# Relative-position attention, then six windowed-attention and gated feed-forward layers

A Trainium2 kernel in raw Bass, and a series of changes to it. Each change is traced through the code, then its result is given.

The kernel applies relative-position attention to eight sequences of 512 tokens and then runs six layers of windowed attention and a gated feed-forward block on a state kept in SBUF. Each engine runs its own instruction stream, and inside a layer `attention` calls `slot` once per 128-token tile and twice more to drain the pipeline, with `ages` selecting which pipeline stages of the current and the two preceding tiles run. The tensor engine works in the eight banks of `PS`; the scalar, vector and pool engines evacuate, rope, scale and split operands into high and low parts for three-matmul products. Semaphores order the engines, and most waits inside `slot` take their count from the tile number through `at`. Counters that look back before the first tile start with a credit of four tiles.

## The inputs

The reference program's inputs, by name, type and shape:

~~~text
L0_attn_x: float32 [8, 512, 128]
L0_attn_W_q: float32 [128, 128]
L0_attn_b_q: float32 [128]
L0_attn_W_k: float32 [128, 128]
L0_attn_b_k: float32 [128]
L0_attn_W_v: float32 [128, 128]
L0_attn_b_v: float32 [128]
L0_attn_W_o: float32 [128, 128]
L0_attn_b_o: float32 [128]
L0_attn_rel_k_table: float32 [5, 8]
L0_attn_rel_v_table: float32 [5, 8]
L0_ffn_Wqkv: float32 [6, 128, 3072]
L0_ffn_q_scale: float32 [6, 64]
L0_ffn_k_scale: float32 [6, 64]
L0_ffn_Wo: float32 [6, 1024, 128]
L0_ffn_ln_g: float32 [6, 128]
L0_ffn_ln_b: float32 [6, 128]
L0_ffn_W1: float32 [6, 128, 682]
L0_ffn_b1: float32 [6, 682]
L0_ffn_W2: float32 [6, 341, 128]
L0_ffn_b2: float32 [6, 128]
~~~

## The kernel

This version passes the check below. Parts that the changes do not touch are left out, as marked.

~~~python
from contextlib import ExitStack
import numpy as np
import concourse.bass as bass
from concourse import mybir
from concourse.alu_op_type import AluOpType as ALU
F32 = mybir.dt.float32
F32R = mybir.dt.float32r
BF16 = mybir.dt.bfloat16
I32 = mybir.dt.int32
ACT = mybir.ActivationFunctionType
X = mybir.AxisListType.X
P = 128
B, N, D = 8, 512, 128
TPS = N // P
H = 16
HA = D // H
HB = 64
INNER = H * HB
W = 32
NW = P // W
PAIRS = H // 2
LAYERS = 6
FF = int(D * 4 * 2 / 3)
FC = [(0, 128), (128, 128), (256, FF - 256)]
MASKED = -1.0e30
SCALE_A = float(np.float32(1.0) / np.sqrt(np.float32(HA)))
RSQRT_SEED = float(0x5F3759DF)
HB1 = HB + 1
C_ID = 0
C_ROPE = C_ID + P
C_MQ = C_ROPE + 4 * TPS * HB
C_MQ0 = C_MQ + 2 * W
C_FAR = C_MQ0 + 2 * W
C_NEAR = C_FAR + P + 1
C_PART = C_NEAR + H
NCONST = C_PART + 4
# ... lines 37 to 67 left out
def bc(ap, where, n):
    ap = ap.unsqueeze(where)
    return ap.broadcast_to([n if i == where else m for i, m in enumerate(ap.shape)])
def rsqrt_steps(eng, sem, count, y, x, half_x, tmp, steps=3):
    def step(instruction):
        nonlocal count
        count = count + 1
        instruction.then_inc(sem, 1)
# ... lines 76 to 87 left out
    def step(instruction):
        nonlocal count
        count = count + 1
        instruction.then_inc(sem, 1)
# ... lines 92 to 101 left out
RSQRT_OPS = 3 + 3 * 3
def norm_and_constants(nc, x, const, state, rank, eps, load_next):
    with ExitStack() as ctx:
        sb = lambda n, s, d=F32: ctx.enter_context(nc.sbuf_tensor(n, s, d))
        sem = lambda n: ctx.enter_context(nc.semaphore(n))
        NT = B * TPS
# ... lines 108 to 119 left out
        def _(sp):
            for s in range(B):
                sp.dma_start(state[:, s, :, :], x[s].rearrange("(t p) d -> p t d", p=P)).then_inc(x_in[s], 16)
            sp.dma_start(rank["const"][:], const).then_inc(const_in, 16)
            load_next(sp)
        @block.gpsimd
        def _(pool):
            pool.memset(rank["mean_w"][:], 1.0 / D).then_inc(const_made, 1)
            pool.wait_ge(const_in, 16)
            pool.tensor_copy(rank["id_bf"][:], rank["const"][:, C_ID:C_ID + P]).then_inc(const_made, 1)
            pool.tensor_copy(rank["mask_bf"][:], rank["const"][:, C_MQ:C_NEAR]).then_inc(const_made, 1)
            pool.wait_ge(const_made, 3)
# ... lines 132 to 150 left out
def relative_attention(nc, x, const, Wq, bq, Wk, bk, Wv, bv, Wo, bo, rel_k, rel_v, state, total, rank):
    with ExitStack() as ctx:
        sb = lambda n, s, d=F32: ctx.enter_context(nc.sbuf_tensor(n, s, d))
        sem = lambda n: ctx.enter_context(nc.semaphore(n))
        G = 4
        NG = H // G
# ... lines 157 to 191 left out
        S = ctx.enter_context(nc.psum_tensor("a_S", [P, 4, 512], F32))
        PT = ctx.enter_context(nc.psum_tensor("a_PT", [P, 2, 512], F32))
        O = ctx.enter_context(nc.psum_tensor("a_O", [P, NG, P], F32))
        M = ctx.enter_context(nc.psum_tensor("a_M", [P, 512], F32))
        SUMS, TURNED, Y = slice(0, 9 * H), slice(160, 160 + P), slice(288, 288 + D)
# ... lines 197 to 247 left out
        NPAIR = TPS * PAIRS
        def region(qt):
            return (0, P, 1) if qt == 0 else (P * qt - 1, P + 1, 0)
        @block.sync
        def _(sp):
            def load_xa(s):
                sp.dma_start(xa[:], normed[:, bass.ds(s, 1), :, :].rearrange("p a t d -> p (a t) d")).then_inc(xa_in, 16)
            def load_xo(s):
                sp.dma_start(xo[:], x[bass.ds(s, 1), :, :].rearrange("a (t p) d -> p (a t) d", p=P)).then_inc(xo_in, 16)
# ... lines 257 to 263 left out
        PAR = 16 * (4 * (2 + 3 * G) + 3 + 1 + 4 + 2)
# ... lines 265 to 298 left out
            def near_products(s, qt):
                if qt >= 2:
                    pe.wait_ge(near_ready, 6 * (s * TPS + qt - 1))
                pe.matmul(S[:, 2 + qt % 2, 0:3 * D], xT[:, 1 + P * qt:1 + P * (qt + 1)], w_all[:], start=True, stop=True)
                pe.matmul(PT[:, qt % 2, 0:2 * D], xT[:, P * qt:P * (qt + 1)], w_all[:, D:3 * D],
                          start=True, stop=True).then_inc(near_mm, 1)
# ... lines 305 to 343 left out
            def turn_sums(s, qt):
                u = s * TPS + qt
                pe.wait_ge(sums_out, u + 1)
                pe.wait_ge(seq_done, u + 1)
                keep = ident.rearrange("p (h c) -> p h c", h=G)[:, :, 0:HA + 1]
                for g in range(NG):
                    last = pe.matmul(M[:, 36 * g:36 * (g + 1)], sumsT[:, g, :], keep, start=True, stop=True,
                                     skip_group_check=True)
                last.then_inc(sums_turned, 1)
            def turn_output(s, qt):
                pe.wait_ge(fin, 4 * (s * TPS + qt) + 4)
                pe.transpose(M[:, TURNED], on[:], ident).then_inc(on_T, 1)
            def project_output(s, qt):
                pe.wait_ge(oT_ready, s * TPS + qt + 1)
                pe.matmul(M[:, Y], oT[:], wo[:], start=True, stop=True).then_inc(y_mm, 1)
# ... lines 359 to 409 left out
            def turn_output(s, qt):
                act.wait_ge(on_T, s * TPS + qt + 1)
                act.activation(oT[:], M[:, TURNED], ACT.Copy).then_inc(oT_ready, 1)
            def copy_sums(s, qt):
                act.wait_ge(summed, s * NPAIR + (qt + 1) * PAIRS)
                act.activation(sumsT[:], O[:], ACT.Copy).then_inc(sums_out, 1)
# ... lines 416 to 450 left out
        def _(dve):
# ... lines 452 to 475 left out
            def add_output(s, qt):
                dve.wait_ge(y_mm, s * TPS + qt + 1)
                if qt == 0:
                    dve.wait_ge(bias_made, 8 + 1 + s)
                dve.tensor_tensor(total[:, bass.ds(s, 1), qt, :], M[:, Y].unsqueeze(1),
                                  xo[:, qt, :].unsqueeze(1), ALU.add).then_inc(seq_done, 1)
# ... lines 482 to 493 left out
            def join_parts(s, c):
                i, g = divmod(c, NG)
                dve.wait_ge(split_ready, 2 * (2 * NG * s + c + 1))
                dve.scalar_tensor_tensor(qkT[:, i, g, :], high[:, c % 2, :].bitcast(F32), part[:, 2 + i:3 + i], lowT[:, c % 2, :],
                                         ALU.mult, ALU.add).then_inc(qkT_ready, 1)
            dve.memset(rden[:], 0.0).then_inc(seq_done, 1)
            with dve.Fori(0, B) as s:
# ... lines 501 to 504 left out
                for i in range(2):
                    dve.wait_ge(prods, 2 * s + i + 1)
                    dve.tensor_reduce(s01[:, i, :, :], prod[:, i, :, :].rearrange("p t (h d) -> p t h d", h=H),
                                      X, ALU.add).then_inc(s01_ready, 1)
                dve.wait_ge(s01_ready, 2 * s + 2)
                dve.tensor_tensor(s01[:, 1, 0, :], s01[:, 1, 0, :], near_mask, ALU.add).then_inc(sm_ready, 1)
                dve.wait_ge(sm_ready, 3 * s + 1)
                dve.tensor_tensor(sm[:], s01[:, 0, :, :], s01[:, 1, :, :], ALU.max).then_inc(sm_ready, 1)
                dve.wait_ge(sm_ready, 3 * s + 2)
                dve.tensor_scalar(sm[:], sm[:], -SCALE_A, None, ALU.mult).then_inc(sm_ready, 1)
                dve.wait_ge(sm_ready, 3 * s + 3)
                maxima(s, 0)
                for n in range(NPAIR):
# ... lines 518 to 529 left out
                    if at == PAIRS - 1:
                        dve.wait_ge(nm_ready, s * NPAIR + n + 1)
                        for i in range(2):
                            dve.scalar_tensor_tensor(d01[:, i, :], s01[:, i, qt, :], SCALE_A, nm[:, qt % 2, :],
                                                     ALU.mult, ALU.add).then_inc(d01_ready, 1)
                normalize(s, TPS - 1)
                add_output(s, TPS - 1)
            dve.wait_ge(seq_done, B * TPS + 1)
            dve.wait_ge(state_made, B)
def windowed_layers(nc, Wqkv, qs, ks, Wout, ln_g, ln_b, W1, b1, W2, b2, state, total, rank, out):
    with ExitStack() as ctx:
        sb = lambda n, s, d=F32: ctx.enter_context(nc.sbuf_tensor(n, s, d))
        sem = lambda n: ctx.enter_context(nc.semaphore(n))
        w_hi, w_lo = sb("w_hi", [P, 3 * INNER], F32R), sb("w_lo", [P, 3 * INNER], F32R)
        w_out = sb("w_out", [P, PAIRS, D])
        qk_scale = sb("qk_scale", [P, 4, HB])
        rope = sb("rope", [P, 4, TPS, HB])
        w1_raw = sb("w1_raw", [P, 2 * FF])
        w1_hi, w1_lo = sb("w1_hi", [P, 2 * FF], F32R), sb("w1_lo", [P, 2 * FF], F32R)
        w2 = sb("w2", [P, 3, D])
        b1c = sb("b1c", [P, 2, 3])
        gbc = sb("gbc", [P, 2])
        b2c = sb("b2c", [P, 1])
        xh, xl = sb("xh", [P, N], F32R), sb("xl", [P, N], F32R)
        sq = sb("sq", [P, 2, INNER])
        t1 = sb("t1", [P, 2, 2, INNER])
        w_raw = t1[:].rearrange("p a b n -> p (a b n)")[:, 0:3 * INNER]
        t2 = sb("t2", [P, 2, INNER])
        ss = sb("ss", [P, 2 * H])
        rn = sb("rn", [P, 2 * H])
        halves3 = sb("halves3", [P, 2 * H])
        half_ss, rn_tmp = sb("half_ss", [P, 2 * H]), sb("rn_tmp", [P, 2 * H])
        qT = sb("qT", [P, PAIRS, P])
        kT = sb("kT", [P, 2, PAIRS, W + P])
        va = sb("va", [P, 2, 2, PAIRS, HB1])
        vs = sb("vs", [P, 2, 3, PAIRS, HB1])
        m = sb("m", [P, 2, PAIRS])
        shared = sb("shared", [P, 3, INNER])
        e = shared[:, 0, :].rearrange("p (j r k) -> p j r k", j=PAIRS, r=2)
        pw = shared[:, 1, :].rearrange("p (j r k) -> p j r k", j=PAIRS, r=2)
        pT = shared[:, 2, :].rearrange("p (j q) -> p j q", j=PAIRS)
        hT = shared[:].rearrange("p a (b n) -> p (a b) n", b=2).rearrange("p (a j) n -> p a j n", a=2)
        rden = sb("rden", [P, 2, PAIRS])
        on = sb("on", [P, PAIRS, 2, HB])
# ... lines 574 to 582 left out
        PS = ctx.enter_context(nc.psum_tensor("PS", [P, 8, 512], F32))
# ... lines 584 to 586 left out
        RN_OPS = RSQRT_OPS + 1
        FIRST_STEPS, MORE_STEPS = 1, 2
        RN_FIRST, RN_MORE = 1 + 3 + 3 * FIRST_STEPS, 4 * MORE_STEPS
        CREDIT = 4
        FFW_IN = 16 * (1 + 3 * 3 + 2 + 1)
        VS_IN = 16 * 8
        def placed(par, w):
            return ((0, None, 1, 2), (0, 1, 2, None))[par][w]
# ... lines 595 to 625 left out
        sqf_made, var_mm, f_chain, rb_mm = sem("sqf_made"), sem("var_mm"), sem("f_chain"), sem("rb_mm")
        xn_made, fh_made, fl_made = sem("xn_made"), sem("fh_made"), sem("fl_made")
        g_mm, a_mm = sem("g_mm"), sem("a_mm")
        gel_made, h_made = sem("gel_made"), sem("h_made")
        y2_mm = sem("y2_mm")
        ffn_done = sem("ffn_done")
        out_mm, totaled = sem("out_mm"), sem("totaled")
        block = ctx.enter_context(nc.Block())
        def attention(eng, lay, slot):
            for t in range(TPS):
                slot(lay, 0, t, range(min(t + 1, 3)))
            with eng.Fori(1, B - 1) as s:
                for t in range(TPS):
                    slot(lay, s, t, range(3))
            for t in range(TPS):
                slot(lay, B - 1, t, range(3))
            for t in range(2):
                slot(lay, B, t, range(t + 1, 3))
        def at(T, back, n, i):
            return n * (T - back + CREDIT) + i
        def next_half(s, t):
            if t == 0:
                return s, 1
            if t == 2 and not (isinstance(s, int) and s == B - 1):
                return s + 1, 0
            return None
        def half_source(s, half, rows):
            first = N // 2 * half + (1 if rows.start == 0 else 0)
            return state[rows, bass.ds(s, 1), first:first + N // 2].rearrange("p a n -> p (a n)")
        def halves(lay, s, half):
            return 2 * (lay * B + s) + half
        def half_free(eng, lay, s, half):
            eng.wait_ge(v_mm, 2 * (lay * (B * TPS) + s * TPS + 2 * half - 2 + CREDIT))
        def number(lay, s, t):
            return lay * (B * TPS) + s * TPS + t
        def before(s, t, n=1):
            return (s, t - n) if t >= n else (s - 1, t - n + TPS)
        def split_rest(eng, lay, s, half):
            half_free(eng, lay, s, half)
            eng.wait_ge(ffn_done, lay * B + s + 1)
            eng.wait_ge(xh_made, 2 * halves(lay, s, half) + 2)
            cols = slice(N // 2 * half, N // 2 * (half + 1))
            for n, rows in enumerate((slice(0, 64), slice(64, P))):
                if n:
                    eng.wait_ge(xl_made, 2 * halves(lay, s, half) + 1)
                eng.tensor_tensor(xl[rows, cols], half_source(s, half, rows), xh[rows, cols].bitcast(F32),
                                  ALU.subtract).then_inc(xl_made, 1)
        def feed_forward(eng, step):
            with eng.Fori(0, B // 2 - 1) as i:
                step(i, i + 1)
            step(B // 2 - 1, None)
        @block.sync
        def _(sp):
            def load_attention(lay):
                sp.dma_start(w_raw, Wqkv[bass.ds(lay, 1), :, :].rearrange("a c n -> (a c) n")).then_inc(raw_in, 16)
                sp.dma_start(w_out[:], Wout[bass.ds(lay, 1), :, :].rearrange("a (j p) d -> p (a j) d", p=P)).then_inc(wout_in, 16)
                for i, v in enumerate((qs, ks)):
                    v = v[bass.ds(lay, 1), :]
                    wide = v.broadcast_to([P, HB])
                    sp.dma_start(qk_scale[:, 2 * i, :], wide).then_inc(scale_in, 16)
                    sp.dma_start(qk_scale[:, 2 * i + 1, 0:32], wide[:, 32:64]).then_inc(scale_in, 16)
                    sp.dma_start(qk_scale[:, 2 * i + 1, 32:64], wide[:, 0:32]).then_inc(scale_in, 16)
# ... lines 688 to 700 left out
            def layer(lay, prefetch):
                def slot(lay, s, t, ages):
                    T = number(lay, s, t)
                    sm, tm = before(s, t)
                    if 1 in ages:
                        sp.wait_ge(v_made, at(T, 1, 2, 2))
                        sp.wait_ge(pv_mm, at(T, 3, 2, 2))
                        now, last = tm % 2, 1 - tm % 2
                        for par in range(2):
                            r = 2 * W * par
                            for to, tile, row, n in [(r, last, P - W, W)] + [(r + W, now, 0, W)]:
                                sp.dma_start(vs[to:to + n, now, 0, :, :], va[row:row + n, tile, par, :, :]).then_inc(vs_in[now], 16)
                            for w in range(1, NW):
                                k = placed(par, w)
                                if k is not None:
                                    sp.dma_start(vs[r:r + 2 * W, now, k, :, :],
                                                 va[W * (w - 1):W * (w + 1), now, par, :, :]).then_inc(vs_in[now], 16)
                    if isinstance(s, int) and (s, t) == (0, 2):
                        sp.wait_ge(ffn_done, lay * B + B)
                        load_ffn(lay)
# ... lines 721 to 734 left out
        def _(pool):
            pool.memset(zeros[:], 0.0).then_inc(made, 1)
            pool.memset(va[:], 1.0).then_inc(made, 1)
            pool.memset(fsf[:, :, 0:1], 0.0).then_inc(made, 1)
            pool.memset(kT[:], 0.0).then_inc(made, 1)
            pool.memset(b1c[:], 0.0).then_inc(made, 1)
            pool.memset(halves3[:], 1.5).then_inc(made, 1)
            pool.wait_ge(made, 6)
            def layer(lay):
                pool.wait_ge(scale_in, 96 * lay + 96)
                pool.wait_ge(attn_done, lay * (B * TPS) + TPS)
                for i in range(4):
                    pool.tensor_tensor(rope[:, i, :, :],
                                       rank["const"][:, C_ROPE + i * TPS * HB:C_ROPE + (i + 1) * TPS * HB].rearrange("p (t d) -> p t d", t=TPS),
                                       bc(qk_scale[:, i, :], 1, TPS), ALU.mult).then_inc(rope_made, 1)
                def slot(lay, s, t, ages):
                    T = number(lay, s, t)
                    mine = t1[:, t % 2, :, :]
                    def add(i, roped, done):
                        pool.wait_ge(roped, at(T, 0, 2, 2))
                        pool.tensor_tensor(mine[:, i, :], mine[:, i, :], t2[:, i, :], ALU.add).then_inc(done, 1)
                    def scale(i, added, done):
                        pool.wait_ge(added, at(T, 0, 1, 1))
                        h = mine[:, i, :].rearrange("p (h d) -> p h d", h=H)
                        pool.tensor_tensor(h, h, bc(rn[:, H * i:H * (i + 1)], 2, HB), ALU.mult).then_inc(done, 1)
                    if 0 in ages:
                        add(1, rk_made, addk_made)
                    if 1 in ages:
                        pool.wait_ge(kT_made, at(T, 2, 2, 2))
                        pool.wait_ge(s_mm, at(T, 3, 1, 1))
                        pool.sem_inc(carry_begun, 1)
                        pool.tensor_copy(kT[:, 1 - t % 2, :, 0:W], kT[:, t % 2, :, P:P + W]).then_inc(carried, 1)
                    if 0 in ages:
                        add(0, rq_made, addq_made)
                        pool.wait_ge(rn_chain, RN_FIRST * (T + 1))
                        rsqrt_refine(pool, rn_more, RN_MORE * T, rn[:], half_ss[:], rn_tmp[:], halves3[:], MORE_STEPS)
                        pool.wait_ge(rn_more, RN_MORE * (T + 1))
                        scale(1, addk_made, kn_made)
                        new = next_half(s, t)
                        if new is not None:
                            pool.wait_ge(kn_made, at(T, 0, 1, 1))
                            split_rest(pool, lay, *new)
                            pool.wait_ge(xl_made, 2 * halves(lay, *new) + 2)
                        scale(0, addq_made, qn_made)
                attention(pool, lay, slot)
                def norm(i):
                    for a in range(2):
                        pool.wait_ge(cen_made, lay * B + i * 2 + a + 3)
                        pool.tensor_tensor(sqf[:, a, :], cen[:, a, :], cen[:, a, :], ALU.mult).then_inc(sqf_made, 1)
                def step(old, new):
                    if new is not None:
                        norm(new)
# ... lines 787 to 791 left out
        def _(pe):
            def split_matmul(out, hi, lo, w_hi, w_lo):
                pe.matmul(out, hi, w_hi, start=True, stop=False)
                pe.matmul(out, lo, w_hi, start=False, stop=False)
                return pe.matmul(out, hi, w_lo, start=False, stop=True)
            def project(i, c, bank, t, done):
                cols = slice(INNER * i + 512 * c, INNER * i + 512 * (c + 1))
                split_matmul(PS[:, bank, :], xh[:, P * t:P * (t + 1)], xl[:, P * t:P * (t + 1)],
                             w_hi[:, cols], w_lo[:, cols]).then_inc(done, 1)
            def turn(bank, source, done):
                for j in range(4):
                    last = pe.transpose(PS[:, bank, P * j:P * (j + 1)], source(j), ident)
                last.then_inc(done, 1)
            def score_pairs(t, pairs):
                for pair in pairs:
                    for w in range(NW):
                        for par in range(2):
                            rows = slice(HB * par, HB * (par + 1))
                            last = pe.matmul(PS[W * w:W * (w + 1), 2 + par, 2 * W * pair:2 * W * (pair + 1)],
                                             qT[rows, pair, W * w:W * (w + 1)],
                                             kT[rows, t % 2, pair, W * w:W * (w + 2)],
                                             start=False, stop=True, skip_group_check=True)
                return last
# ... lines 815 to 825 left out
            def slot(lay, s, t, ages):
                T = number(lay, s, t)
# ... lines 828 to 860 left out
                if mix:
# ... lines 862 to 866 left out
                    if project_new:
                        pe.wait_ge(sqk_made, at(T, 0, 2, 2))
                        pe.wait_ge(rk_made, at(T, 0, 2, 2))
                    pe.wait_ge(pT_made, at(T, 2, 2, 2))
                    pe.sem_inc(pv_begun, 1)
# ... lines 872 to 883 left out
                if score:
                    pe.wait_ge(qn_made, at(T, 1, 1, 1))
                    for c in range(2):
                        if project_new:
                            pe.wait_ge(sqq_made, at(T, 0, 2, c + 1))
                            pe.wait_ge(rq_made, at(T, 0, 2, c + 1))
                        turn(6 + c, lambda j: roped(0)(4 * c + j), qt_mm)
                if mix:
                    pe.wait_ge(oT_made, at(T, 2, 2, 2))
                    for pair in range(PAIRS):
                        last = pe.matmul(PS[:, 1, 0:P], w_out[:, pair, :], oT[:, pair, :],
                                         start=(pair == 0), stop=(pair == PAIRS - 1))
                    last.then_inc(y_mm, 1)
                if score:
                    pe.wait_ge(carried, at(T, 1, 1, 1))
                    for c in range(2):
                        pe.wait_ge(qT_made, at(T, 1, 2, c + 1))
                        pe.wait_ge(kT_made, at(T, 1, 2, c + 1))
                        pe.sem_inc(s_begun, 1)
                        last = score_pairs(tile1, range(4 * c, 4 * (c + 1)))
                    last.then_inc(s_mm, 1)
                if project_new:
                    for c in range(2):
                        project(2, c, 4 + c, t, v_mm)
                if list(ages) == [1, 2]:
                    for a in range(2):
                        mean(lay, 0, a, 6 + a)
                if list(ages) == [2]:
                    for a in range(2):
                        variance(lay, 0, a, 6)
            def mean(lay, i, a, bank):
                pe.wait_ge(fsf_made, 2 * (lay * B + i * 2 + a) + 2)
                pe.matmul(PS[:, bank, :], mean_w[:], fsf[:, a, 0:N], start=True, stop=True).then_inc(mean_mm, 1)
            def variance(lay, i, a, bank):
                pe.wait_ge(sqf_made, lay * B + i * 2 + a + 1)
                for t in range(TPS):
                    last = pe.matmul(PS[:, bank, TPS * a + t:TPS * a + t + 1], sqf[:, a, P * t:P * (t + 1)], mean_w[:, 0:1],
                                     start=True, stop=True, skip_group_check=True)
                last.then_inc(var_mm, 1)
            def spread(lay, i, a, bank):
                pe.wait_ge(f_chain, (lay * (B // 2) + i + 1) * RN_OPS)
                for t in range(TPS):
                    last = pe.matmul(PS[:, bank, P * t:P * (t + 1)], rstd[:, TPS * a + t:TPS * a + t + 1].broadcast_to([P, P]),
                                     ident, start=True, stop=True, skip_group_check=True)
                last.then_inc(rb_mm, 1)
            def feed(lay):
                def hidden(i, a, j):
                    U = lay * B + i * 2 + a
# ... lines 932 to 934 left out
                    for k, (sem_read, done) in enumerate(((gel_made, g_mm), (h_made, a_mm))):
                        bank = 2 + (6 * a + 2 * j + k) % 4
                        pe.wait_ge(sem_read, 3 * U + j + 1)
                        cols = slice(FF * (1 - k) + o, FF * (1 - k) + o + w)
                        split_matmul(PS[0:w, bank, :], w1_hi[:, cols], w1_lo[:, cols], fh[:, a, :], fl[:, a, :]).then_inc(done, 1)
                def output(i, a):
                    U = lay * B + i * 2 + a
                    pe.wait_ge(ffn_done, U + B - 1)
                    pe.wait_ge(h_made, 3 * U + 5)
                    for j, (o, w) in enumerate(FC):
                        last = pe.matmul(PS[:, (0, 6)[a], :], w2[0:w, j, :], hT[0:w, a, j, :], start=(j == 0), stop=(j == 2))
                    last.then_inc(y2_mm, 1)
                def step(old, new):
                    def both(stage, banks):
                        if new is not None:
                            for a in range(2):
                                stage(lay, new, a, banks[a])
# ... lines 952 to 961 left out
                    both(spread, (1, 7))
                    output(old, 1)
                pe.wait_ge(attn_done, lay * (B * TPS) + B * TPS + TPS)
                pe.wait_ge(hi1_made, lay + 1)
                pe.wait_ge(lo1_made, lay + 1)
                pe.wait_ge(ffw_in, FFW_IN * lay + FFW_IN)
                for a in range(2):
                    spread(lay, 0, a, (1, 7)[a])
                feed_forward(pe, step)
            pe.wait_ge(made, 6)
            with pe.Fori(0, LAYERS) as lay:
                pe.wait_ge(ffn_done, lay * B + B)
                pe.wait_ge(wout_in, 16 * lay + 16)
                attention(pe, lay, slot)
                feed(lay)
            for s in range(B):
                pe.wait_ge(ffn_done, LAYERS * B + s + 1)
                if s >= 4:
                    pe.wait_ge(totaled, s - 3)
# ... lines 981 to 984 left out
        def _(act):
            copy = lambda o, i: act.activation(o, i, ACT.Copy)
            def shift(lay, i):
                for a in range(2):
                    act.wait_ge(cen_made, lay * B + i * 2 + a + 1)
                    now = state[:, bass.ds(i * 2 + a, 1), 1:N + 1].rearrange("p a n -> p (a n)")
                    copy(fsf[0:64, a, 0:N], now[0:64]).then_inc(fsf_made, 1)
                    copy(fsf[64:P, a, 1:N + 1], now[64:P]).then_inc(fsf_made, 1)
            def split_half(lay, s, half):
                half_free(act, lay, s, half)
                act.wait_ge(ffn_done, lay * B + s + 1)
                act.wait_ge(xl_made, 2 * halves(lay, s, half))
                cols = slice(N // 2 * half, N // 2 * (half + 1))
                for rows in (slice(0, 64), slice(64, P)):
                    copy(xh[rows, cols], half_source(s, half, rows)).then_inc(xh_made, 1)
            def slot(lay, s, t, ages):
                T = number(lay, s, t)
                p = t % 2
                def weigh(c):
                    act.wait_ge(pt_mm, at(T, 3, 2, c + 1))
                    act.wait_ge(e_made, at(T, 2, 2, c + 1))
                    act.activation(pw[:, 4 * c:4 * (c + 1), :, :], e[:, 4 * c:4 * (c + 1), :, :], ACT.Exp).then_inc(pw_made, 1)
                def square(i, c, bank, projected, done):
                    act.wait_ge(projected, at(T, 0, 2, c + 1))
                    act.wait_ge(ss_made, at(T, 1, 2, i + 1))
                    act.activation(sq[:, i, 512 * c:512 * (c + 1)], PS[:, bank, :], ACT.Square).then_inc(done, 1)
                def pairs(buffer, c, bank, done):
                    copy(buffer[:, 4 * c:4 * (c + 1), :], PS[:, bank, :].rearrange("p (j q) -> p j q", j=4)).then_inc(done, 1)
                def turned_k(c):
                    act.wait_ge(s_mm, at(T, 3, 1, 1))
                    act.wait_ge(carried, at(T, 2, 1, 1))
                    act.wait_ge(kt_mm, at(T, 1, 2, c + 1))
                    copy(kT[:, 1 - p, 4 * c:4 * (c + 1), W:],
                         PS[:, 4 + c, :].rearrange("p (j q) -> p j q", j=4)).then_inc(kT_made, 1)
                def turned_q(c):
                    act.wait_ge(s_mm, at(T, 2, 1, 1))
                    act.wait_ge(qt_mm, at(T, 1, 2, c + 1))
                    pairs(qT, c, 6 + c, qT_made)
# ... lines 1023 to 1049 left out
                if 0 in ages:
# ... lines 1051 to 1055 left out
                    for c in range(2):
                        act.wait_ge(v_mm, at(T, 0, 2, c + 1))
                        copy(va[:, p, :, 4 * c:4 * (c + 1), 0:HB],
                             PS[:, 4 + c, :].rearrange("p (j r d) -> p r j d", j=4, r=2)).then_inc(v_made, 1)
                if list(ages) == [1, 2]:
                    act.wait_ge(attn_done, lay * (B * TPS) + 2 * TPS + TPS)
                    shift(lay, 0)
            def feed(lay):
                def step(old, new):
                    if new is not None:
                        shift(lay, new)
                    for a in range(2):
                        for j, (o, w) in enumerate(FC):
                            C = (lay * B + old * 2 + a) * 3 + j
                            act.wait_ge(g_mm, C + 1)
                            act.wait_ge(h_made, C + 1)
                            act.activation(gel[0:w, (3 * a + j) % 2, :], PS[0:w, 2 + (6 * a + 2 * j) % 4, :], ACT.Gelu,
                                           bias=b1c[0:w, 1, j:j + 1]).then_inc(gel_made, 1)
                feed_forward(act, step)
            act.wait_ge(made, 6)
            copy(credit[:, 47:48], zeros[:, 0, 0:1]).then_inc(gel_made, 2)
            with act.Fori(0, LAYERS) as lay:
                act.wait_ge(raw_in, 16 * lay + 16)
                for i in (1, 0, 2):
                    copy(w_hi[:, INNER * i:INNER * (i + 1)], w_raw[:, INNER * i:INNER * (i + 1)]).then_inc(hi_made, 1)
                split_half(lay, 0, 0)
                attention(act, lay, slot)
                act.wait_ge(ffw_in, FFW_IN * lay + FFW_IN)
                copy(w1_hi[:], w1_raw[:]).then_inc(hi1_made, 1)
                feed(lay)
        @block.vector
        def _(dve):
            def center(lay, i, a, bank):
                U = lay * B + i * 2 + a
                dve.wait_ge(fsf_made, 2 * U + 2)
                dve.wait_ge(mean_mm, U + 1)
                dve.tensor_tensor(cen[:, a, :], fsf[:, a, 0:N], PS[:, bank, :], ALU.subtract).then_inc(cen_made, 1)
            def deviations(lay, i, bank):
                V = lay * (B // 2) + i
                dve.wait_ge(var_mm, lay * B + i * 2 + 2)
                dve.tensor_scalar(var[:], PS[:, bank, 0:2 * TPS], 1e-5, None, ALU.add).then_inc(f_chain, 1)
                dve.wait_ge(f_chain, V * RN_OPS + 1)
                rsqrt_steps(dve, f_chain, V * RN_OPS + 1, rstd[:], var[:], half_v[:], f_tmp[:])
            def norm(lay, i, a, bank):
                U = lay * B + i * 2 + a
                dve.wait_ge(rb_mm, U + 1)
                dve.wait_ge(ffw_in, FFW_IN * lay + FFW_IN)
                dve.tensor_tensor(cen[:, a, :], cen[:, a, :], PS[:, bank, :], ALU.mult).then_inc(xn_made, 1)
                dve.wait_ge(xn_made, 2 * U + 1)
                dve.tensor_scalar(cen[:, a, :], cen[:, a, :], gbc[:, 0:1], gbc[:, 1:2], ALU.mult, ALU.add).then_inc(xn_made, 1)
                dve.wait_ge(xn_made, 2 * U + 2)
                dve.tensor_copy(fh[:, a, :], cen[:, a, :]).then_inc(fh_made, 1)
                dve.wait_ge(fh_made, U + 1)
                dve.tensor_tensor(fl[:, a, :], cen[:, a, :], fh[:, a, :].bitcast(F32), ALU.subtract).then_inc(fl_made, 1)
            def slot(lay, s, t, ages):
                T = number(lay, s, t)
                s2, tile2 = before(s, t, 2)
                p = t % 2
                def rope_half(i, c, bank, squared, turned, added, done):
                    dve.wait_ge(squared, at(T, 0, 2, c + 1))
                    dve.wait_ge(turned, at(T, 2, 2, 2))
                    dve.wait_ge(added, at(T, 1, 1, 1))
                    src = PS[:, bank, :].rearrange("p (h d) -> p h d", h=8)
                    cols = slice(512 * c, 512 * (c + 1))
                    o1 = t1[:, p, i, cols].rearrange("p (h d) -> p h d", h=8)
                    o2 = t2[:, i, cols].rearrange("p (h d) -> p h d", h=8)
                    dve.tensor_tensor(o1, src, bc(rope[:, 2 * i, t, :], 1, 8), ALU.mult)
                    dve.tensor_tensor(o2[:, :, 0:32], src[:, :, 32:64], bc(rope[:, 2 * i + 1, t, 0:32], 1, 8), ALU.mult)
                    dve.tensor_tensor(o2[:, :, 32:64], src[:, :, 0:32], bc(rope[:, 2 * i + 1, t, 32:64], 1, 8),
                                      ALU.mult).then_inc(done, 1)
                def square_sum(i, squared):
                    dve.wait_ge(squared, at(T, 0, 2, 2))
                    dve.tensor_reduce(ss[:, H * i:H * (i + 1)], sq[:, i, :].rearrange("p (h d) -> p h d", h=H),
                                      X, ALU.add).then_inc(ss_made, 1)
                if 2 in ages:
                    dve.wait_ge(s_mm, at(T, 2, 1, 1))
                    dve.tensor_reduce(m[:].rearrange("p r j -> p (r j)"),
                                      PS[:, 2:4, :].rearrange("p r (j k) -> p (r j) k", j=PAIRS), X, ALU.max).then_inc(m_made, 1)
                    dve.wait_ge(m_made, T - 1)
                    for c in range(2):
                        js = slice(4 * c, 4 * (c + 1))
                        dve.wait_ge(pw_made, at(T, 3, 2, c + 1))
                        dve.tensor_tensor(e[:, js, :, :].rearrange("p j r k -> p r j k"),
                                          PS[:, 2:4, 256 * c:256 * (c + 1)].rearrange("p r (j k) -> p r j k", j=4),
                                          bc(m[:, :, js], 3, 2 * W), ALU.subtract).then_inc(e_made, 1)
                if 0 in ages:
                    rope_half(1, 0, 0, sqk_made, kt_mm, addk_made, rk_made)
                    rope_half(1, 1, 1, sqk_made, kt_mm, addk_made, rk_made)
                    rope_half(0, 0, 6, sqq_made, qt_mm, addq_made, rq_made)
                if 2 in ages:
                    for c in range(2):
                        dve.wait_ge(pv_mm, at(T, 2, 2, c + 1))
                        dve.wait_ge(ot_mm, at(T, 3, 2, c + 1))
                        bank = (4, 0)[c]
                        o = PS[:, bank:bank + 2, 0:4 * HB1].rearrange("p r (j e) -> p r j e", e=HB1)
                        js = slice(4 * c, 4 * (c + 1))
                        dve.reciprocal(rden[:, :, js], o[:, :, :, HB]).then_inc(rden_made, 1)
                        dve.wait_ge(rden_made, 2 * (T - 2) + c + 1)
                        dve.tensor_tensor(on[:, js, :, :].rearrange("p j r d -> p r j d"), o[:, :, :, 0:HB],
                                          bc(rden[:, :, js], 3, HB), ALU.mult).then_inc(on_made, 1)
                if 0 in ages:
                    rope_half(0, 1, 7, sqq_made, qt_mm, addq_made, rq_made)
                    square_sum(0, sqq_made)
                    square_sum(1, sqk_made)
                    dve.wait_ge(ss_made, at(T, 0, 2, 2))
                    dve.wait_ge(qn_made, at(T, 1, 1, 1))
                    dve.tensor_scalar(ss[:], ss[:], 1e-24, None, ALU.max).then_inc(rn_chain, 1)
                    dve.wait_ge(rn_chain, RN_FIRST * T + 1)
                    rsqrt_steps(dve, rn_chain, RN_FIRST * T + 1, rn[:], ss[:], half_ss[:], rn_tmp[:], FIRST_STEPS)
                if 2 in ages:
                    dve.wait_ge(y_mm, at(T, 2, 1, 1))
                    dve.wait_ge(ffn_done, lay * B + s2 + 1)
                    now = state[:, bass.ds(s2, 1), 1 + P * tile2:1 + P * (tile2 + 1)]
                    dve.tensor_tensor(now, PS[:, 1, 0:P].unsqueeze(1), now, ALU.add).then_inc(attn_done, 1)
                if list(ages) == [1, 2]:
                    dve.wait_ge(addq_made, at(T, 1, 1, 1))
                    for a in range(2):
                        center(lay, 0, a, 6 + a)
            def feed(lay):
                def hidden(i, a, j):
                    U = lay * B + i * 2 + a
                    o, w = FC[j]
                    dve.wait_ge(a_mm, 3 * U + j + 1)
                    dve.wait_ge(gel_made, 3 * U + j + 3)
                    dve.scalar_tensor_tensor(hT[0:w, a, j, :], PS[0:w, 2 + (6 * a + 2 * j + 1) % 4, :],
                                             b1c[0:w, 0, j:j + 1], gel[0:w, (3 * a + j) % 2, :],
                                             ALU.add, ALU.mult).then_inc(h_made, 1)
                def finish(i, a):
                    U = lay * B + i * 2 + a
                    dve.wait_ge(y2_mm, U + 1)
                    dve.wait_ge(attn_done, lay * (B * TPS) + (i * 2 + a + 1) * TPS + TPS)
                    dve.wait_ge(fsf_made, 2 * U + 2)
                    now = state[:, bass.ds(i * 2 + a, 1), 1:N + 1].rearrange("p a n -> p (a n)")
                    dve.scalar_tensor_tensor(now, PS[:, (0, 6)[a], :], b2c[:, 0:1], now, ALU.add, ALU.add).then_inc(ffn_done, 1)
                def step(old, new):
                    hidden(old, 0, 0)
                    hidden(old, 0, 1)
# ... lines 1193 to 1206 left out
                feed_forward(dve, step)
            dve.wait_ge(made, 6)
            tile_counts = ((v_mm, 2), (pv_mm, 2), (attn_done, 1), (oT_made, 2), (on_made, 2), (y_mm, 1), (ot_mm, 2),
                           (qt_mm, 2), (kt_mm, 2), (k_mm, 2), (q_mm, 2), (sqq_made, 2), (sqk_made, 2), (rq_made, 2),
                           (rk_made, 2), (addq_made, 1), (addk_made, 1), (ss_made, 2), (qn_made, 1), (kn_made, 1),
                           (carried, 1), (qT_made, 2), (kT_made, 2), (v_made, 2), (s_mm, 1), (e_made, 2), (pw_made, 2),
                           (pt_mm, 2), (pT_made, 2))
            for i, (target, n) in enumerate(((cen_made, 2), (h_made, 2), (ffn_done, B))):
                dve.memset(credit[:, i:i + 1], 0.0).then_inc(target, n)
            for i, (target, n) in enumerate(tile_counts):
                dve.memset(credit[:, 3 + i:4 + i], 0.0).then_inc(target, CREDIT * n)
            with dve.Fori(0, LAYERS) as lay:
                dve.wait_ge(rope_made, 4 * lay + 4)
                for n, i in enumerate((1, 0, 2)):
                    dve.wait_ge(hi_made, 3 * lay + n + 1)
                    cols = slice(INNER * i, INNER * (i + 1))
                    dve.tensor_tensor(w_lo[:, cols], w_raw[:, cols], w_hi[:, cols].bitcast(F32), ALU.subtract).then_inc(lo_made, 1)
                split_rest(dve, lay, 0, 0)
                attention(dve, lay, slot)
                deviations(lay, 0, 6)
                dve.wait_ge(hi1_made, lay + 1)
                dve.tensor_tensor(w1_lo[:], w1_raw[:], w1_hi[:].bitcast(F32), ALU.subtract).then_inc(lo1_made, 1)
                for a in range(2):
                    norm(lay, 0, a, (1, 7)[a])
                feed(lay)
            for s in range(B):
                dve.wait_ge(out_mm, s + 1)
                dve.tensor_tensor(total[:, s, :, :], PS[:, 2 + s % 4, :].rearrange("p (t d) -> p t d", t=TPS),
                                  total[:, s, :, :], ALU.add).then_inc(totaled, 1)
def build(nc, x, Wq, bq, Wk, bk, Wv, bv, Wo, bo, rel_k, rel_v, Wqkv, qs, ks, Wout, ln_g, ln_b,
          W1, b1, W2, b2, const, out):
    with ExitStack() as ctx:
        sb = lambda n, s, d=F32: ctx.enter_context(nc.sbuf_tensor(n, s, d))
# ... lines 1240 to 1245 left out
_INS = ["x", "W_q", "b_q", "W_k", "b_k", "W_v", "b_v", "W_o", "b_o", "rel_k_table", "rel_v_table"]
_INS = ["L0_attn_" + n for n in _INS] + ["L0_ffn_" + n for n in (
    "Wqkv", "q_scale", "k_scale", "Wo", "ln_g", "ln_b", "W1", "b1", "W2", "b2")]
def kernel(**inputs):
# ... lines 1250 to 1253 left out
    for name in _INS + ["const"]:
        a = constants() if name == "const" else np.ascontiguousarray(inputs[name])
        arrays["in_" + name] = a
        args.append(nc.dram_tensor("in_" + name, a.shape, mybir.dt.from_np(a.dtype), kind="ExternalInput").ap())
    args.append(nc.dram_tensor("out_0", (B, N, D), F32, kind="ExternalOutput").ap())
# ... lines 1259 to 1261 left out
~~~

## The check

Each version is built for the chip and then run in the instruction-level simulator with its race detector on. The run must end, and the outputs must be finite and agree with the reference within bounds. A version can fail by a data race (a PSUM bank conflict among them), a semaphore race, a deadlock, NaN or inf, wrong values, a read of memory that it has not written, or a refusal by the build. The simulator fills memory that was never written with NaN and refuses most reads of bytes that still belong to an earlier tile.

## Change 1, to the kernel above

~~~diff
--- before.py
+++ after.py
@@ -540,6 +540,7 @@
     with ExitStack() as ctx:
         sb = lambda n, s, d=F32: ctx.enter_context(nc.sbuf_tensor(n, s, d))
         sem = lambda n: ctx.enter_context(nc.semaphore(n))
+        VALUES = 3
         w_hi, w_lo = sb("w_hi", [P, 3 * INNER], F32R), sb("w_lo", [P, 3 * INNER], F32R)
         w_out = sb("w_out", [P, PAIRS, D])
         qk_scale = sb("qk_scale", [P, 4, HB])
@@ -561,7 +562,7 @@
         half_ss, rn_tmp = sb("half_ss", [P, 2 * H]), sb("rn_tmp", [P, 2 * H])
         qT = sb("qT", [P, PAIRS, P])
         kT = sb("kT", [P, 2, PAIRS, W + P])
-        va = sb("va", [P, 2, 2, PAIRS, HB1])
+        va = sb("va", [P, VALUES, 2, PAIRS, HB1])
         vs = sb("vs", [P, 2, 3, PAIRS, HB1])
         m = sb("m", [P, 2, PAIRS])
         shared = sb("shared", [P, 3, INNER])
@@ -632,13 +633,9 @@
         out_mm, totaled = sem("out_mm"), sem("totaled")
         block = ctx.enter_context(nc.Block())
         def attention(eng, lay, slot):
-            for t in range(TPS):
-                slot(lay, 0, t, range(min(t + 1, 3)))
-            with eng.Fori(1, B - 1) as s:
+            for s in range(B):
                 for t in range(TPS):
-                    slot(lay, s, t, range(3))
-            for t in range(TPS):
-                slot(lay, B - 1, t, range(3))
+                    slot(lay, s, t, range(min(s * TPS + t + 1, 3)))
             for t in range(2):
                 slot(lay, B, t, range(t + 1, 3))
         def at(T, back, n, i):
~~~

The change gives va a third slot through VALUES = 3 and replaces the eng.Fori loop in attention with a Python loop that unrolls all B sequences. Two things are to be checked: whether every slot call with an integer s gets the same ages, next_half result and wait values as in the loop, and whether the larger va fits in SBUF with its writers and readers agreeing on slots.

The new loop passes `range(min(s * TPS + t + 1, 3))` with `TPS` = 4. For s = 0 the lengths are 1, 2, 3 and 3, equal to `min(t + 1, 3)`. For s from 1 to 7 the sum is at least 5, which gives `range(3)`. The two slots with s = `B` stay, so a layer still has 34. At t = 2 `next_half` excludes only s = `B - 1`, so integers 1 to 6 give `(s + 1, 0)`, as the loop variable did, and `number` yields equal counts. The other printed test, `isinstance(s, int) and (s, t) == (0, 2)`, still holds only for s = 0.

`va` is written at `p = t % 2` and read at `now, last = tm % 2, 1 - tm % 2`; both name only slots 0 and 1, and slot 2 receives just the memset. It grows from 8,320 to 12,480 bytes a partition, and the printed `windowed_layers` tensors then total 136,860. By their indexing, `state`, `total` and the constants need 38,516, and `fsf`, `fh`, `fl` and `oT` 16,392. The 191,768 bytes stay under the roughly 208 KiB that the Trainium skill's SBUF page calls usable, which leaves about 21,000 for the tensors not sized here, such as `mean_w`, `zeros` and `credit`.

Verdict: it passes the check.

Result: the version passed the check.

## Change 2, to the kernel above

~~~diff
--- before.py
+++ after.py
@@ -665,9 +665,7 @@
             eng.wait_ge(ffn_done, lay * B + s + 1)
             eng.wait_ge(xh_made, 2 * halves(lay, s, half) + 2)
             cols = slice(N // 2 * half, N // 2 * (half + 1))
-            for n, rows in enumerate((slice(0, 64), slice(64, P))):
-                if n:
-                    eng.wait_ge(xl_made, 2 * halves(lay, s, half) + 1)
+            for rows in (slice(0, 64), slice(64, P)):
                 eng.tensor_tensor(xl[rows, cols], half_source(s, half, rows), xh[rows, cols].bitcast(F32),
                                   ALU.subtract).then_inc(xl_made, 1)
         def feed_forward(eng, step):
@@ -772,9 +770,7 @@
                         scale(1, addk_made, kn_made)
                         new = next_half(s, t)
                         if new is not None:
-                            pool.wait_ge(kn_made, at(T, 0, 1, 1))
                             split_rest(pool, lay, *new)
-                            pool.wait_ge(xl_made, 2 * halves(lay, *new) + 2)
                         scale(0, addq_made, qn_made)
                 attention(pool, lay, slot)
                 def norm(i):
~~~

The change removes the xl_made wait between the two subtractions in split_rest, and the kn_made and xl_made waits around its call on the pool engine. Two things are to be checked: whether the pool operations from scale(1, ...) to scale(0, ...) depend on no unfinished result of one another, and whether every reader of xl waits for an xl_made count that covers both row ranges.

`scale(1, ...)` updates `mine[:, 1, :]`, the subtractions write `xl` from `state` and `xh`, and `scale(0, ...)` updates `mine[:, 0, :]`. No one of them writes what another touches, but the Q7 cores still meet. `scale(1, ...)` spans 128 partitions, so core 4 reads 64 to 79. The subtraction over `slice(64, P)` starts at partition 64 and deals its groups of sixteen from there, so core 0 reads 64 to 79. The waits left before it, on `v_mm`, `ffn_done` and `xh_made`, do not count the completion of `scale(1, ...)`; `kn_made` does.

The Trainium skill's GPSIMD page says a core starts the next instruction once its own share is finished. Core 0 can thus read partitions 64 to 79 while core 4 is still there, which can corrupt data or hang the engine. `scale(0, ...)` against the second subtraction is the mirror fault, later in the queue.

For `xl_made`, the printed `act.wait_ge(xl_made, 2 * halves(lay, s, half))` still asks for an even count covering both row ranges of earlier halves.

Verdict: it fails with a data race.

Result: the version failed with a data race.

~~~text
RaceCondition: Serialization hazard (Pool instruction with Q7 core 4 reading SBUF partitions 64-79 then Pool instruction with Q7 core 0 reading SBUF partitions 64-79): the earlier instruction is Pool instruction #200 and engine Pool is only synchronized with Pool instructions through #199 when the current instruction issues; two Q7 cores both reading, or both writing, the same 16 SBUF partitions at the same time can corrupt data and hang the Pool engine (seen on trn2 hardware). Make the Pool engine wait for the earlier instruction's completion before it issues the current one.
Earlier instruction:
[cut]
~~~

## Change 3, to the kernel above

~~~diff
--- before.py
+++ after.py
@@ -1076,7 +1076,7 @@
             copy(credit[:, 47:48], zeros[:, 0, 0:1]).then_inc(gel_made, 2)
             with act.Fori(0, LAYERS) as lay:
                 act.wait_ge(raw_in, 16 * lay + 16)
-                for i in (1, 0, 2):
+                for i in range(3):
                     copy(w_hi[:, INNER * i:INNER * (i + 1)], w_raw[:, INNER * i:INNER * (i + 1)]).then_inc(hi_made, 1)
                 split_half(lay, 0, 0)
                 attention(act, lay, slot)
@@ -1130,18 +1130,18 @@
                 if 2 in ages:
                     dve.wait_ge(s_mm, at(T, 2, 1, 1))
                     dve.tensor_reduce(m[:].rearrange("p r j -> p (r j)"),
-                                      PS[:, 2:4, :].rearrange("p r (j k) -> p (r j) k", j=PAIRS), X, ALU.max).then_inc(m_made, 1)
+                                      PS[:, 4:6, :].rearrange("p r (j k) -> p (r j) k", j=PAIRS), X, ALU.max).then_inc(m_made, 1)
                     dve.wait_ge(m_made, T - 1)
                     for c in range(2):
                         js = slice(4 * c, 4 * (c + 1))
                         dve.wait_ge(pw_made, at(T, 3, 2, c + 1))
                         dve.tensor_tensor(e[:, js, :, :].rearrange("p j r k -> p r j k"),
-                                          PS[:, 2:4, 256 * c:256 * (c + 1)].rearrange("p r (j k) -> p r j k", j=4),
+                                          PS[:, 4:6, 256 * c:256 * (c + 1)].rearrange("p r (j k) -> p r j k", j=4),
                                           bc(m[:, :, js], 3, 2 * W), ALU.subtract).then_inc(e_made, 1)
                 if 0 in ages:
+                    rope_half(0, 0, 2, sqq_made, qt_mm, addq_made, rq_made)
+                    rope_half(0, 1, 3, sqq_made, qt_mm, addq_made, rq_made)
                     rope_half(1, 0, 0, sqk_made, kt_mm, addk_made, rk_made)
-                    rope_half(1, 1, 1, sqk_made, kt_mm, addk_made, rk_made)
-                    rope_half(0, 0, 6, sqq_made, qt_mm, addq_made, rq_made)
                 if 2 in ages:
                     for c in range(2):
                         dve.wait_ge(pv_mm, at(T, 2, 2, c + 1))
~~~

The change copies w_hi in the order 0, 1, 2, reads the scores from PS[:, 4:6], and alters the banks, halves and order of the first rope_half calls. Two things are to be checked: whether the PS banks the vector engine reads are those score_pairs and project write, and whether each query and key half is roped once per tile, with rq_made and rk_made reaching their awaited counts.

`score_pairs` writes `PS` at `2 + par`, banks 2 and 3, while the maximum and the subtraction now read `PS[:, 4:6]`, where `project(2, c, 4 + c, t, v_mm)` puts values. The banks disagree. With the later `rope_half(0, 1, 7, ...)` kept, a tile raises `rq_made` three times and `rk_made` once. At tile 0 `add(1, rk_made, addk_made)` needs 10, and the credit of 8 plus 1 gives 9, so the pool would stall. Both faults lie inside `attention(dve, lay, slot)`, which the in-order vector queue reaches only after it has made `w_lo`.

The scalar engine now copies `w_hi` in the order 0, 1, 2, one `hi_made` each. The vector engine still runs `for n, i in enumerate((1, 0, 2))` with `dve.wait_ge(hi_made, 3 * lay + n + 1)`. In layer 0 its first pass has n = 0 and i = 1: it waits for 1 and reads columns 1024 to 2047. A count of 1 shows only that columns 0 to 1023 are copied. The copy into the columns being read is the second one, so this read of `w_hi` races with that write.

Verdict: it fails with a data race.

Result: the version failed with a data race.

~~~text
RaceCondition: Single-core race (core 0)
READ(w_hi) without proper synchronization with prior op WRITE(w_hi) which is Activation instruction #1003, but this READ is only synchronized with Activation instructions through #1002.
Prior Instruction I-7376 : ACT Activation out=[dt.float32r@w_hi_set+1024:[[3072, 128], [1, 1024]]] in=[dt.float32@t1_set+1024:[[4096, 128], [1, 1024]], 0, 1, 0] func=ActivationFunctionType.Copy  update:S[hi_made]++1
Current Instruction I-8482 : DVE TensorTensor wait:S[hi_made]>=R[DVE_tmp_8479] out=[dt.float32r@w_lo_set+1024:[[3072, 128], [1, 1024]]] in=[dt.float32@t1_set+1024:[[4096, 128], [1, 1024]], dt.float32@w_hi_set+1024:[[3072, 128], [1, 1024]]] op=AluOpType.subtract  update:S[lo_made]++1
~~~

## Change 4, to the kernel above

~~~diff
--- before.py
+++ after.py
@@ -665,9 +665,7 @@
             eng.wait_ge(ffn_done, lay * B + s + 1)
             eng.wait_ge(xh_made, 2 * halves(lay, s, half) + 2)
             cols = slice(N // 2 * half, N // 2 * (half + 1))
-            for n, rows in enumerate((slice(0, 64), slice(64, P))):
-                if n:
-                    eng.wait_ge(xl_made, 2 * halves(lay, s, half) + 1)
+            for rows in (slice(0, 64), slice(64, P)):
                 eng.tensor_tensor(xl[rows, cols], half_source(s, half, rows), xh[rows, cols].bitcast(F32),
                                   ALU.subtract).then_inc(xl_made, 1)
         def feed_forward(eng, step):
~~~

The change removes the xl_made wait between the two row ranges in split_rest, so the two subtractions are issued back to back. Two things are to be checked: whether the two tensor_tensor calls write disjoint parts of xl and neither reads what the other writes, and whether every wait on xl_made that guards xl or xh asks for a count that only both completions can reach.

The first subtraction writes `xl[0:64, cols]` and the second `xl[64:P, cols]`. Each reads `state` and `xh` over its own rows, and neither writes those, so they are disjoint and independent. On the pool engine each spans 64 partitions: cores 0 to 3 take 0 to 63, then the same cores take 64 to 127. So no two cores share a partition group. The full-width `scale` calls on either side stay fenced by `pool.wait_ge(kn_made, at(T, 0, 1, 1))` and the `xl_made` wait after `split_rest`. On the vector engine both inputs of each subtraction start at one partition.

Every half still adds 2 to `xl_made`. `split_half` waits for `2 * halves(lay, s, half)` before it overwrites `xh`, and `split_rest` waits for the `xh_made` that follows, so a half starts from exactly that count. The pool's `2 * halves(lay, *new) + 2` therefore needs both completions, in whichever order they come. The scalar engine's next `2 * halves` is the same even number, so `xh` is not replaced under either subtraction.

Verdict: it passes the check.

Result: the version passed the check.
